# A change to a kernel

A Trainium2 kernel in raw Bass. Each change is traced through the code before it is run; then its result is given, and at the end why.

## The inputs

From the reference program:

~~~python
kernel_name = 'mk_vit_tower_d2_tok_img1024_r4_e45bf7'
~~~

The reference program's inputs, by name, type and shape:

~~~text
x: float32 [32, 3, 96, 96]
L0_tok_W_lin: float32 [256, 768]
L0_tok_b_lin: float32 [256]
L0_tok_class_token: float32 [1, 1, 256]
L0_tok_position_embeddings: float32 [1, 37, 256]
L0_attn_wq: float32 [16, 64, 256]
L0_attn_wk: float32 [16, 64, 256]
L0_attn_wv: float32 [16, 64, 256]
L0_attn_wo: float32 [256, 1024]
L0_ffn_w1: float32 [256, 1024]
L0_ffn_b1: float32 [1024]
L0_ffn_w2: float32 [1024, 256]
L0_ffn_b2: float32 [256]
L1_attn_Wq: float32 [256, 1024]
L1_attn_Wk: float32 [256, 1024]
L1_attn_Wv: float32 [256, 1024]
L1_attn_Wo: float32 [1024, 256]
L1_attn_bo: float32 [256]
L1_ffn_gate_weight: float32 [8, 256]
L1_ffn_w1: float32 [8, 1024, 256]
L1_ffn_b1: float32 [8, 1024]
L1_ffn_w2: float32 [8, 256, 1024]
L1_ffn_b2: float32 [8, 256]
~~~

## The kernel

This version passes the check below. Parts that the changes do not touch are left out, as marked.

~~~python
from contextlib import ExitStack
import concourse.bass as bass
from concourse import mybir
F32 = mybir.dt.float32
F32R = mybir.dt.float32r
BF16 = mybir.dt.bfloat16
I32 = mybir.dt.int32
ALU = mybir.AluOpType
ACT = mybir.ActivationFunctionType
AX_X = mybir.AxisListType.X
P = 128
B, C, IMG, PATCH = 32, 3, 96, 16
SIDE = IMG // PATCH
TOK = SIDE * SIDE + 1
D = 256
KD = D // P
KF = C * PATCH * PATCH // P
HEADS, DH = 16, 64
HD = HEADS * DH
KO = HD // P
FF = 1024
KH = FF // P
E = 8
TOPK = 4 * 256 * 6
NLOG = B * TOK * E
GI = 3
GW = GI * TOK + 1
NG = -(-B // GI)
NTOK = [min(GI, B - g * GI) * TOK for g in range(NG)]
T = (NG - 1) * GW + NTOK[-1]
VLAG = 2
LAG = 3
GC = 3
CW = GC * GW
NC = -(-NG // GC)
CHUNKS = [(c * CW, min(CW, T - c * CW)) for c in range(NC)]
MW = 2 * -(-T // (2 * NC))
MCHUNKS = [(c * MW, min(MW, T - c * MW)) for c in range(NC)]
GROUPS = [list(range(c * GC, min((c + 1) * GC, NG))) for c in range(NC)]
QH = 4
NQ = HEADS // QH
QUADS = [(c, g, t) for c in range(NC) for g in GROUPS[c] for t in range(NQ)]
EPS = 1e-5
UNIT = 256.0
MAGIC = 1.5 * 2.0 ** 23
KNOT = 64.0
MAGIC_KNOT = MAGIC * KNOT
BL = 32
BIG = 3.4028234663852886e38
S_POS = 0
S_CLS = S_POS + KD * TOK
S_BLIN = S_CLS + KD
S_BO = S_BLIN + KD
# ... lines 54 to 57 left out
S_GATE = S_B2M + KD * E
S_END = S_GATE + KD * E
SPLITS = 4
NP = KH * NC // 2
PIECE = KD * 1024
WSLOTS = 4
def vit_tower(nc, x, w_lin, weights, small, ident_in, mask_in, b1_in, out):
    with ExitStack() as ctx:
        def sb(name, shape, dt=F32):
            return ctx.enter_context(nc.sbuf_tensor(name, shape, dt))
        def sem(name):
            return ctx.enter_context(nc.semaphore(name))
# ... lines 70 to 74 left out
        work = sb("work", [P, HEADS, CW])
        vbuf = sb("vbuf", [P, 2, HD])
        probs = sb("probs", [P, 4, QH * GW])
        probsT = sb("probsT", [P, 2, QH * GW])
# ... lines 79 to 89 left out
        identb = sb("identb", [P, P], BF16)
        maskb = sb("maskb", [P, 2, QH, GW], BF16)
# ... lines 92 to 94 left out
        c_knot0 = sb("c_knot0", [P, 1])
        c_knot1 = sb("c_knot1", [P, 1])
        negmax = sb("negmax", [P, 4 * QH])
        maxes = sb("maxes", [P, 4 * QH])
        sums = sb("sums", [P, 4 * QH])
        rsum = sb("rsum", [P, 4 * QH])
        count = sb("count", [P, 2])
# ... lines 102 to 110 left out
        bank = {n: ctx.enter_context(nc.psum_tensor(n, [P, 512], F32))
                for n in ("D0", "D1", "S0", "S1", "T0", "T1", "O0", "O1")}
        BD = [bank["D0"], bank["D1"]]
        BS = [bank["S0"], bank["S1"]]
        BT = [bank["T0"], bank["T1"]]
        BO = [bank["O0"], bank["O1"]]
        BH = BD + BS
        small_in = sem("small_in")
        mats_in = sem("mats_in")
        raw_in = [sem("raw_in0"), sem("raw_in1")]
        patch_in = [sem(f"patch_in{n}") for n in range(NC - 1)]
# ... lines 122 to 140 left out
        qk_act = [sem(f"qk_act{n}") for n in range(2)]
# ... lines 142 to 144 left out
        s_mm = [sem(f"s_mm{n}") for n in range(2)]
        s_max = [sem(f"s_max{n}") for n in range(2)]
        s_exp = [sem(f"s_exp{n}") for n in range(2)]
# ... lines 148 to 150 left out
        t_dve = [sem(f"t_dve{n}") for n in range(2)]
        o_mm = [sem(f"o_mm{n}") for n in range(2)]
        o_high = [sem(f"o_high{n}") for n in range(2)]
        o_low = [sem(f"o_low{n}") for n in range(2)]
# ... lines 155 to 188 left out
        FIRST_W = 1 + NC
        NSTART = FIRST_W + 1
        NPIECE = FIRST_W + len(weights)
        def piece_split(i):
            return (start_split, i + 1) if i < NSTART else (pool_split, i - NSTART + 1)
        def piece_place(i):
            if i == 0:
                return [wslot[:, WSLOTS - 1, k, 0:KF * D] for k in range(2)]
            if i < FIRST_W:
                c = i - 1
                return [hid[:, c % 2, k, 0:KF * CHUNKS[c][1]] for k in range(2)]
            return [wslot[:, (i - FIRST_W) % WSLOTS, k, :] for k in range(2)]
        def piece_raw(i):
            if 2 <= i <= 3:
                n = KF * CW
                return work[:, :, :].rearrange("p m n -> p (m n)")[:, (i - 2) * n:(i - 2) * n + piece_size(i)]
            if i == 4:
                return vbuf[:, :, :].rearrange("p s n -> p (s n)")[:, 0:piece_size(i)]
            return raw[:, (i if i < 2 else i - 3) % 2, 0:piece_size(i)]
        def landed(eng, i):
            if 2 <= i <= 4:
                eng.wait_ge(patch_in[i - 2], 16)
            else:
                k = i if i < 2 else i - 3
                eng.wait_ge(raw_in[k % 2], 16 * (k // 2 + 1))
        def piece_size(i):
            return KF * D if i == 0 else KF * CHUNKS[i - 1][1] if i < FIRST_W else PIECE
# ... lines 216 to 226 left out
        W_QKVO = [0, 6]
        W_FF, W_MOE = 4, 10
        def weight(j, k, width):
            return wslot[:, j % WSLOTS, k, :].rearrange("p (a n) -> p a n", n=width)
        def wait_weight(eng, j):
            eng.wait_ge(*piece_split(FIRST_W + j))
        def heads(t):
            return [2 * QH * (t // 2) + t % 2 + 2 * i for i in range(QH)]
        def cols(g):
            return slice(g * GW, g * GW + NTOK[g])
# ... lines 237 to 246 left out
        def ff_rows(p, k):
            c, m = 2 * p // KH, 2 * p % KH
            return hid[:, c % 2, k, :].rearrange("p (m n) -> p m n", n=CW)[:, m:m + 2, 0:CHUNKS[c][1]]
        def moe_add(pool, e, c, dc):
            a, w = MCHUNKS[c]
            j = (e * NC + c) * KD + dc
            pool.wait_ge(m_y, j + 1)
            if j >= KD * NC:
                pool.wait_ge(h_moe, j - KD * NC + 1)
            nc.gpsimd.tensor_tensor(h[:, dc, a:a + w], h[:, dc, a:a + w], moe_y(j)[:, 0:w],
                                    ALU.add).then_inc(h_moe, 1)
        def moe_first(pool, j):
            c, dc = j // KD, j % KD
            a, w = MCHUNKS[c]
            pool.wait_ge(gb_act, c + 1)
            pool.wait_ge(m_y, j + 1)
            y = moe_y0(j)[:, 0:w]
            nc.gpsimd.tensor_tensor(y, y, moe_gate(0, c)[:, 0:w], ALU.mult).then_inc(y0_gated, 1)
            pool.wait_ge(y0_gated, j + 1)
            nc.gpsimd.tensor_tensor(h[:, dc, a:a + w], h[:, dc, a:a + w], y, ALU.add).then_inc(h_moe, 1)
        def moe_y0(j):
            return vbuf[:, j // 3, j % 3 * CW:(j % 3 + 1) * CW] if j < 6 else probs[:, j - 6, 0:CW]
        def moe_g(s):
            return work[:, s % 4, :]
        def moe_y(j):
            return work[:, 4 + j % 4, :]
        def moe_gate(e, c):
            return work[:, 8 + (e % 2) * NC + c, :]
        def heads_out(k, c, t, a, nt):
            m = QH * (t // 2)
            return hid[:, c % 2, k, :].rearrange("p (m n) -> p m n", n=CW)[:, m:m + QH, a:a + nt]
        def out_pair(pair, nt):
            return BO[pair % 2][:, 0:QH * GW].rearrange("p (m n) -> p m n", n=GW)[:, :, 0:nt]
        def quads(c):
            mine = [q for q in range(len(QUADS)) if QUADS[q][0] == c]
            tail = LAG + VLAG
            n = 2 * KO // tail
            steps = [(q, None, ()) for q in mine]
            for k in range(tail):
                ms = range(k * n, (k + 1) * n if k < tail - 1 else 2 * KO) if c + 1 < NC else ()
                steps.append((mine[-1] + 1 + k, k, ms))
            return mine, steps
        def qk_sides(l, c):
            if c == 0:
                sides = [(2 * l, i) for i in range(2 - l, NC)]
                return {5 * k: v for k, v in enumerate(sides)}, {5 * k + 4: v for k, v in enumerate(sides)}
            if c == 1:
                return {}, {}
            return {2 * KO - 4: (2 * l + 1, c - 2)}, {2 * KO - 1: (2 * l + 1, c - 2)}
        block = ctx.enter_context(nc.Block())
        @block.sync
        def _(sp):
            for i in range(NPIECE):
# ... lines 300 to 311 left out
                if 0 < i < FIRST_W:
                    dst = dst.rearrange("p (k n) -> p k n", k=KF)
                sp.dma_start(dst, src).then_inc(patch_in[i - 2] if 2 <= i <= 4 else raw_in[(i if i < 2 else i - 3) % 2], 16)
                if i == 1:
                    sp.dma_start(prm[:, :], small).then_inc(small_in, 16)
# ... lines 317 to 334 left out
            def split(i):
                pool.wait_ge(high_ready, i + 1)
                high, low = piece_place(i)
                nc.gpsimd.tensor_tensor(low, piece_raw(i), high.bitcast(F32), ALU.subtract).then_inc(pool_split, 1)
            def split_part(i, k):
                pool.wait_ge(high_ready, i + 1)
                high, low = piece_place(i)
                sl = slice(k * PIECE // SPLITS, (k + 1) * PIECE // SPLITS)
                nc.gpsimd.tensor_tensor(low[:, sl], piece_raw(i)[:, sl], high.bitcast(F32)[:, sl],
                                        ALU.subtract).then_inc(pool_split if k == SPLITS - 1 else pool_part, 1)
# ... lines 345 to 393 left out
        def _(pe):
            def hidden(slot, kk, a, w):
                return [hid[:, slot, k, kk * CW + a:kk * CW + a + w] for k in range(2)]
            def normed(kk, sl):
                return [xn[:, k, kk, sl] for k in range(2)]
# ... lines 399 to 409 left out
            NORMED = [h_set, h_attn[0], h_ff, h_attn[1]]
            def mean(n, c):
                a, w = CHUNKS[c]
                pe.wait_ge(NORMED[n], KD * (c + 1))
                if c >= 1:
                    pe.wait_ge(ln_xc[n], c)
                for k in range(KD):
                    mm = pe.matmul(BT[0][:, 0:w], mean_w[:, :], h[:, k, a:a + w],
                                   start=(k == 0), stop=(k == KD - 1))
                mm.then_inc(ln_mean[n], 1)
            def variance(n, c):
                a, w = CHUNKS[c]
                pe.wait_ge(ln_sq[n], c + 1)
                if c >= 1:
                    pe.wait_ge(ln_out[n], c)
                for k in range(KD):
                    mm = pe.matmul(BT[1][:, 0:w], mean_w[:, :], sq[:, k, 0:w],
                                   start=(k == 0), stop=(k == KD - 1))
                mm.then_inc(ln_var[n], 1)
            def attention(l, n):
                q_w, k_w, v_w, o_w = (W_QKVO[l] + i for i in range(4))
                def project_qk(c, ms):
                    if not ms:
                        return
                    a, w = CHUNKS[c]
                    means, variances = qk_sides(l, c)
                    if 0 in ms:
                        pe.wait_ge(ln_out[n], c + 1)
                    for m in ms:
                        j = 2 * KO * c + m
                        wj = (q_w, k_w)[m // KO]
                        if c == 0 and m % KO == 0:
                            wait_weight(pe, wj)
                        if m >= 4:
                            pe.wait_ge(qk_act[l], j - 3)
                        elif m < 2 and c >= 1:
                            pe.wait_ge((v_act, v_dve)[m][l], GROUPS[c - 1][-1] + 1)
                        elif c >= 1:
                            pe.wait_ge(s_exp[l], QH * (quads(c - 1)[0][-1] + m - 2))
                        elif m < 2 and l == 0:
                            pe.wait_ge(h_set, KD * (NC - 1) + m + 1)
                        elif l == 1 and c == 0:
                            pe.wait_ge(ff_t, KH * NC - 3 + m)
                        mc = m % KO
                        split_products(pe, BH[m % 4][:, 0:w],
                                       lambda i: [weight(wj, k, HD)[:, i, mc * P:(mc + 1) * P] for k in range(2)],
                                       lambda i: normed(i, slice(a, a + w)), KD, qk_mm[l])
                        if m in means:
                            if c >= 1:
                                pe.wait_ge(t_dve[l], quads(c - 1)[0][-1] + 1)
                            mean(*means[m])
                        if m in variances:
                            variance(*variances[m])
                def project_v(g):
                    if g == 0:
                        wait_weight(pe, v_w)
                    c = g // GC
                    for half in range(2):
                        if g == 0:
                            pe.wait_ge(qk_act[l], 2 * KO - 3 + half)
                        elif g % GC == 0:
                            pe.wait_ge(h_attn[l], KD * (c - 1) + half + 1)
                        else:
                            pe.wait_ge((v_act, v_dve)[half][l], g)
                        split_products(pe, BD[half][0:NTOK[g], :],
                                       lambda i: normed(i, cols(g)),
                                       lambda i: [weight(v_w, k, HD)[:, i, half * 512:(half + 1) * 512]
                                                  for k in range(2)], KD, v_mm[l])
                def scores(q):
                    c, g, t = QUADS[q]
                    nt, a = NTOK[g], g * GW - CHUNKS[c][0]
                    if q == 0:
                        pe.wait_ge(masks, 2)
                        pe.wait_ge(mats_in, 64)
                    if t == 0 and g % GC == 0:
                        pe.wait_ge(qk_act[l], 2 * KO * (c + 1))
                    if q >= 2:
                        pe.wait_ge(s_exp[l], QH * (q - 1))
                    bank4 = BS[q % 2][0:nt, 0:QH * GW].rearrange("p (h n) -> p h n", h=QH)[:, :, 0:nt]
                    pe.matmul(bank4, identb[0:nt, 0:nt], maskb[0:nt, l, :, 0:nt], start=True, stop=False,
                              skip_group_check=True)
                    r = DH * (t % 2)
                    for i, hd in enumerate(heads(t)):
                        mm = pe.matmul(BS[q % 2][0:nt, i * GW:i * GW + nt],
                                       work[r:r + DH, hd // 2, a:a + nt], work[r:r + DH, KO + hd // 2, a:a + nt],
                                       start=False, stop=(i == QH - 1), skip_group_check=True)
                    mm.then_inc(s_mm[l], 1)
                def transposes(q):
                    c, g, t = QUADS[q]
                    nt = NTOK[g]
                    pe.wait_ge(p_norm[l], q + 1)
                    if t == 0 and g % GC == 0 and qk_sides(l, c)[0]:
                        norm, chunk = list(qk_sides(l, c)[0].values())[-1]
                        pe.wait_ge(ln_out[norm], chunk + 1)
                    if q >= 2:
                        pe.wait_ge(t_dve[l], q - 1)
                    for i in range(QH):
                        mm = pe.transpose(BT[q % 2][0:nt, i * GW:i * GW + nt],
                                          probs[0:nt, q % 4, i * GW:i * GW + nt], ident[0:nt, 0:nt])
                    mm.then_inc(t_mm[l], 1)
                def values(q):
                    c, g, t = QUADS[q]
                    nt = NTOK[g]
                    pe.wait_ge(t_dve[l], q + 1)
                    if t == 0:
                        pe.wait_ge(v_act[l], g + 1)
                        pe.wait_ge(v_dve[l], g + 1)
                    if q >= 4:
                        pe.wait_ge(o_low[l], q // 2 - 1)
                    r = DH * (t % 2)
                    for i, hd in enumerate(heads(t)):
                        mm = pe.matmul(BO[q // 2 % 2][r:r + DH, i * GW:i * GW + nt],
                                       vbuf[0:nt, g % 2, hd * DH:(hd + 1) * DH],
                                       probsT[0:nt, q % 2, i * GW:i * GW + nt], start=True, stop=True,
                                       skip_group_check=True)
                    mm.then_inc(o_mm[l], 1)
                def project_out(c):
                    a, w = CHUNKS[c]
                    if c == 0:
                        wait_weight(pe, o_w)
                    pe.wait_ge(o_low[l], NQ // 2 * (GROUPS[c][-1] + 1))
                    for dc in range(KD):
                        if c + 1 < NC:
                            pe.wait_ge(qk_act[l], 2 * KO * (c + 2) - 3 + dc)
                        else:
                            pe.wait_ge((v_act, v_dve)[dc][l], NG)
                        split_products(pe, BD[dc][:, 0:w],
                                       lambda i: [weight(o_w, k, D)[:, i, dc * P:(dc + 1) * P] for k in range(2)],
                                       lambda i: hidden(c % 2, i, 0, w), KO, out_mm[l])
                project_qk(0, range(2 * KO))
                project_v(0)
                for c in range(NC):
                    mine, steps = quads(c)
                    for q, k, ms in steps:
                        project_qk(c + 1, ms)
                        if q in mine:
                            scores(q)
                            if q % NQ == 0 and q > 0:
                                project_v(q // NQ)
                        if q - LAG in mine:
                            transposes(q - LAG)
                        if q - LAG - VLAG in mine:
                            values(q - LAG - VLAG)
                    if c == NC - 1:
                        pe.wait_ge(t_dve[l], len(QUADS))
                        mean(2 * l + 1, NC - 2)
                    project_out(c)
# ... lines 557 to 611 left out
            def router():
                pe.wait_ge(params, 5)
                for g in range(NG):
                    pe.wait_ge(ln_out[3], g // GC + 1)
                    split_products(pe, BO[0][0:NTOK[g], g * E:(g + 1) * E],
                                   lambda i: normed(i, cols(g)),
                                   lambda i: [gateR[:, k, i * E:(i + 1) * E] for k in range(2)], KD,
                                   log_mm)
            def sum_counts(i):
                pe.wait_ge(cnt_ready, i + 1)
                pe.matmul(BT[1][:, 0:1], mean_w[:, :], count[:, i % 2:i % 2 + 1], start=True,
                          stop=True).then_inc(cnt_mm, 1)
# ... lines 624 to 690 left out
        def _(act):
            def high_part(i):
                landed(act, i)
                if place_free(i):
                    act.wait_ge(*place_free(i))
                nc.scalar.activation(piece_place(i)[0], piece_raw(i), ACT.Copy).then_inc(high_ready, 1)
# ... lines 697 to 700 left out
            def square(n, c):
                w = CHUNKS[c][1]
                act.wait_ge(ln_xc[n], c + 1)
                if c >= 1:
                    act.wait_ge(ln_var[n], c)
                nc.scalar.activation(sq[:, :, 0:w], xc[:, :, 0:w], ACT.Square).then_inc(ln_sq[n], 1)
            def inv_root(n, c):
                w = CHUNKS[c][1]
                act.wait_ge(ln_var[n], c + 1)
                if c >= 1:
                    act.wait_ge(ln_out[n], c)
                nc.scalar.activation(rt[:, 0:w], BT[1][:, 0:w], ACT.Ln,
                                     bias=c_eps[:, 0:1]).then_inc(ln_ln[n], 1)
                act.wait_ge(ln_ln[n], c + 1)
                nc.scalar.activation(rs[:, 0:w], rt[:, 0:w], ACT.Exp, scale=-0.5).then_inc(ln_rs[n], 1)
            def attention(l):
                def move_q(c, ms):
                    if not ms:
                        return
                    w = CHUNKS[c][1]
                    means, variances = qk_sides(l, c)
                    for m in ms:
                        act.wait_ge(qk_mm[l], 2 * KO * c + m + 1)
                        nc.scalar.activation(work[:, m, 0:w], BH[m % 4][:, 0:w], ACT.Copy).then_inc(qk_act[l], 1)
                        if l == 0 and c == 0 and m == 7:
                            high_part(FIRST_W + 3)
                        if m - 1 in means:
                            square(*means[m - 1])
                        if c == 0 and m in variances:
                            inv_root(*variances[m])
                def move_v(g):
                    act.wait_ge(v_mm[l], 2 * g + 1)
                    if g >= 2:
                        act.wait_ge(o_mm[l], NQ * (g - 1))
                    nc.scalar.activation(vbuf[0:NTOK[g], g % 2, 0:512], BD[0][0:NTOK[g], :],
                                         ACT.Copy).then_inc(v_act[l], 1)
                def exps(q):
                    c, g, t = QUADS[q]
                    nt = NTOK[g]
                    act.wait_ge(s_max[l], q + 1)
                    if q >= 4:
                        act.wait_ge(t_mm[l], q - 3)
                    for i in range(QH):
                        k = QH * (q % 4) + i
                        nc.scalar.activation(probs[0:nt, q % 4, i * GW:i * GW + nt],
                                             BS[q % 2][0:nt, i * GW:i * GW + nt], ACT.Exp,
                                             bias=negmax[0:nt, k:k + 1], scale=DH ** -0.5,
                                             accum_out=sums[0:nt, k:k + 1]).then_inc(s_exp[l], 1)
                def high_out(pair):
                    c, g, t = QUADS[2 * pair]
                    nt, a = NTOK[g], g * GW - CHUNKS[c][0]
                    act.wait_ge(o_mm[l], 2 * pair + 2)
                    if c >= 2:
                        act.wait_ge(out_mm[l], KD * (c - 1))
                    nc.scalar.activation(heads_out(0, c, t, a, nt), out_pair(pair, nt),
                                         ACT.Copy).then_inc(o_high[l], 1)
                move_q(0, range(2 * KO))
                move_v(0)
                for c in range(NC):
                    mine, steps = quads(c)
                    if c == NC - 1:
                        high_part(FIRST_W + W_QKVO[l] + 4)
                        high_part(FIRST_W + W_QKVO[l] + 5)
                    for q, k, ms in steps:
                        move_q(c + 1, ms)
                        if q in mine:
                            exps(q)
                            if q % NQ == 0 and q > 0:
                                move_v(q // NQ)
                        if q - LAG - VLAG in mine and (q - LAG - VLAG) % 2:
                            high_out((q - LAG - VLAG) // 2)
                    if c + 1 < NC:
                        for side in qk_sides(l, c + 1)[1].values():
                            inv_root(*side)
                square(2 * l + 1, NC - 2)
# ... lines 776 to 783 left out
            def ff_load(s):
                v = ff_bufs(s // 2)[0][:, s % 2, :]
                act.wait_ge(ff1_mm, s + 1)
                if s // 2 >= 3:
                    act.wait_ge(ff_z, s // 2 - 2)
                nc.scalar.activation(v, BH[s % 4][:, 0:CHUNKS[s // KH][1]], ACT.Identity,
                                     bias=c_magic[:, 0:1], scale=UNIT).then_inc(ff_t, 1)
            def ff_distance(p):
                v, a, y1, y0 = ff_bufs(p)
                act.wait_ge(ff_t, 2 * p + 2)
                if p >= 3:
                    act.wait_ge(ff_q, p - 2)
                nc.scalar.activation(a, v, ACT.Abs, bias=c_magic[:, 1:2]).then_inc(ff_abs, 1)
            def ff_knots(p):
                v, a, y1, y0 = ff_bufs(p)
                act.wait_ge(ff_knot, p + 1)
                if p >= 3:
                    act.wait_ge(ff_hid, 2 * (p - 2))
                nc.scalar.activation(y0, y1, ACT.Gelu, bias=c_knot0[:, 0:1], scale=-1.0 / UNIT).then_inc(ff_y0, 1)
                act.wait_ge(ff_frac, p + 1)
                act.wait_ge(ff_y0, p + 1)
                nc.scalar.activation(y1, y1, ACT.Gelu, bias=c_knot1[:, 0:1], scale=-1.0 / UNIT).then_inc(ff_y1, 1)
            def ff_high(p):
                c = 2 * p // KH
                act.wait_ge(ff_z, p + 1)
                if c >= 2:
                    act.wait_ge(ff2_mm, KD * (c - 1))
                nc.scalar.activation(ff_rows(p, 0), ff_bufs(p)[3], ACT.Identity,
                                     bias=c_magic[:, 1:2]).then_inc(ff_hi, 1)
# ... lines 813 to 835 left out
            def spread(e):
                for c, (a, w) in enumerate(MCHUNKS):
                    j = e * NC + c
                    act.wait_ge(gb_mm, j + 1)
                    if e >= 2:
                        act.wait_ge(m_y, KD * ((e - 2) * NC + c + 1))
                    nc.scalar.activation(moe_gate(e, c)[:, 0:w], BT[j % 2][:, 0:w], ACT.Copy).then_inc(gb_act, 1)
# ... lines 843 to 861 left out
        def _(dve):
            done = [0]
            def tick(ins):
                done[0] += 1
                ins.then_inc(dve_line, 1)
                return done[0]
            def link(ins):
                dve.wait_ge(dve_line, tick(ins))
# ... lines 870 to 882 left out
            def low_part(i):
                dve.wait_ge(high_ready, i + 1)
                high, low = piece_place(i)
                nc.vector.tensor_tensor(low, piece_raw(i), high.bitcast(F32), ALU.subtract).then_inc(start_split, 1)
# ... lines 887 to 897 left out
            def center(n, c):
                a, w = CHUNKS[c]
                dve.wait_ge(ln_mean[n], c + 1)
                if c >= 1:
                    dve.wait_ge(ln_out[n], c)
                elif n >= 1:
                    dve.wait_ge(ln_out[n - 1], NC)
                mean = BT[0][:, 0:w].rearrange("p (a n) -> p a n", a=1).to_broadcast([P, KD, w])
                nc.vector.tensor_tensor(xc[:, :, 0:w], h[:, :, a:a + w], mean,
                                        ALU.subtract).then_inc(ln_xc[n], 1)
            def finish(n, c):
                a, w = CHUNKS[c]
                dve.wait_ge(ln_rs[n], c + 1)
                r, t = rs[:, 0:w], rt[:, 0:w]
                link(nc.vector.tensor_tensor(t, r, r, ALU.mult))
                link(nc.vector.scalar_tensor_tensor(t, BT[1][:, 0:w], EPS, t, ALU.add, ALU.mult))
                link(nc.vector.tensor_scalar(t, t, -0.5, 1.5, ALU.mult, ALU.add))
                link(nc.vector.tensor_tensor(r, t, r, ALU.mult))
                x2 = xc[:, :, 0:w]
                rb = rs[:, 0:w].rearrange("p (a n) -> p a n", a=1).to_broadcast([P, KD, w])
                link(nc.vector.tensor_tensor(x2, x2, rb, ALU.mult))
                link(nc.vector.tensor_copy(xn[:, 0, :, a:a + w], x2))
                nc.vector.tensor_tensor(xn[:, 1, :, a:a + w], x2, xn[:, 0, :, a:a + w].bitcast(F32),
                                        ALU.subtract).then_inc(ln_out[n], 1)
# ... lines 922 to 931 left out
            def prepare():
                dve.wait_ge(mats_in, 64)
                nc.vector.tensor_copy(identb[:, :], ident[:, :]).then_inc(masks, 1)
                for l in range(2):
                    for i in range(QH):
                        ins = nc.vector.tensor_copy(maskb[:, l, i, :], maskf[:, l, :])
                ins.then_inc(masks, 1)
                dve.wait_ge(emb_mm, KD * NC)
                nc.vector.memset(
                    hid[:, :, :, :].rearrange("p s k (m n) -> p (s k m) n", n=GW)[:, :, GW - 1:GW].bitcast(F32), 0.0)
                dve.wait_ge(consts, 8)
                for row in (0, BL):
                    nc.vector.tensor_copy(b1r[row:row + 1, :], b1row[row:row + 1, :]).then_inc(b1_ready, 1)
                dve.wait_ge(b1_ready, 2)
                low = b1r[BL:BL + 1, :]
                nc.vector.tensor_tensor(low, b1row[BL:BL + 1, :], low.bitcast(F32), ALU.subtract).then_inc(b1_ready, 1)
            def attention(l):
                def move_v(g):
                    dve.wait_ge(v_mm[l], 2 * g + 2)
                    if g >= 2:
                        dve.wait_ge(o_mm[l], NQ * (g - 1))
                    nc.vector.tensor_copy(vbuf[0:NTOK[g], g % 2, 512:HD], BD[1][0:NTOK[g], :]).then_inc(v_dve[l], 1)
                def row_max(q):
                    c, g, t = QUADS[q]
                    nt = NTOK[g]
                    dve.wait_ge(s_mm[l], q + 1)
                    k = QH * (q % 4)
                    link(nc.vector.tensor_reduce(
                        maxes[0:nt, k:k + QH],
                        BS[q % 2][0:nt, 0:QH * GW].rearrange("p (h n) -> p h n", h=QH)[:, :, 0:nt], AX_X, ALU.max))
                    nc.vector.tensor_scalar(negmax[0:nt, k:k + QH], maxes[0:nt, k:k + QH], -DH ** -0.5, None,
                                            ALU.mult).then_inc(s_max[l], 1)
                def invert_sums(q):
                    c, g, t = QUADS[q]
                    nt, k = NTOK[g], QH * (q % 4)
                    dve.wait_ge(s_exp[l], QH * (q + 1))
                    nc.vector.reciprocal(rsum[0:nt, k:k + QH], sums[0:nt, k:k + QH]).then_inc(s_inv[l], 1)
                def move_t(q):
                    c, g, t = QUADS[q]
                    nt = NTOK[g]
                    dve.wait_ge(t_mm[l], q + 1)
                    if q >= 2:
                        dve.wait_ge(o_mm[l], q - 1)
                    nc.vector.tensor_copy(
                        probsT[0:nt, q % 2, :].rearrange("p (h n) -> p h n", h=QH)[:, :, 0:nt],
                        BT[q % 2][0:nt, 0:QH * GW].rearrange("p (h n) -> p h n", h=QH)[:, :, 0:nt],
                    ).then_inc(t_dve[l], 1)
                def low_out(pair):
                    c, g, t = QUADS[2 * pair]
                    nt, a = NTOK[g], g * GW - CHUNKS[c][0]
                    dve.wait_ge(o_high[l], pair + 1)
                    nc.vector.tensor_tensor(heads_out(1, c, t, a, nt), out_pair(pair, nt),
                                            heads_out(0, c, t, a, nt).bitcast(F32),
                                            ALU.subtract).then_inc(o_low[l], 1)
                def add_out(c):
                    a, w = CHUNKS[c]
                    for dc in range(KD):
                        dve.wait_ge(out_mm[l], KD * c + dc + 1)
                        if l == 0:
                            ins = nc.vector.tensor_tensor(h[:, dc, a:a + w], BD[dc][:, 0:w], h[:, dc, a:a + w],
                                                          ALU.add)
                        else:
                            ins = nc.vector.scalar_tensor_tensor(
                                h[:, dc, a:a + w], BD[dc][:, 0:w], prm[:, S_BO + dc:S_BO + dc + 1],
                                h[:, dc, a:a + w], ALU.add, ALU.add)
                        ins.then_inc(h_attn[l], 1)
# ... lines 998 to 1001 left out
                    prepare()
                move_v(0)
                for c in range(NC):
                    mine, steps = quads(c)
                    sides = list(qk_sides(l, c + 1)[0].values()) if c + 1 < NC else []
                    for q, k, ms in steps:
                        if q in mine:
                            row_max(q)
                        if q - LAG in mine:
                            move_t(q - LAG)
                        if q - 1 in mine:
                            invert_sums(q - 1)
                        if q in mine and q % NQ == 0 and q > 0:
                            move_v(q // NQ)
                        if sides and k == LAG + VLAG - 1:
                            center(*sides[0])
                        if q - LAG - VLAG in mine and (q - LAG - VLAG) % 2:
                            low_out((q - LAG - VLAG) // 2)
                    for side in sides:
                        finish(*side)
                    if c == NC - 1:
# ... lines 1023 to 1025 left out
            def ff_find(p):
# ... lines 1027 to 1032 left out
                nc.vector.scalar_tensor_tensor(a, kn, MAGIC_KNOT, a, ALU.subtract, ALU.subtract).then_inc(ff_frac, 1)
                nc.vector.tensor_scalar(v, v, MAGIC, None, ALU.max).then_inc(ff_pos, 1)
            def ff_interp(p):
                v, a, dy, y0 = ff_bufs(p)
                dve.wait_ge(ff_lin, p + 1)
                nc.vector.scalar_tensor_tensor(y0, y0, KNOT, a, ALU.mult, ALU.subtract).then_inc(ff_q, 1)
            def ff_round(p):
                v, a, dy, y0 = ff_bufs(p)
                dve.wait_ge(ff_q, p + 1)
                dve.wait_ge(ff_pos, p + 1)
                nc.vector.scalar_tensor_tensor(y0, y0, UNIT / KNOT, v, ALU.mult, ALU.add).then_inc(ff_z, 1)
            def ff_low(p):
                dve.wait_ge(ff_hi, p + 1)
                nc.vector.scalar_tensor_tensor(ff_rows(p, 1), ff_bufs(p)[3], MAGIC, ff_rows(p, 0).bitcast(F32),
                                               ALU.subtract, ALU.subtract).then_inc(ff_hid, 2)
# ... lines 1048 to 1078 left out
            attention(1)
            finish(3, 2)
            center(3, 3)
            dve.wait_ge(o_mm[1], len(QUADS))
            for t, value in ((logits, BIG), (keys, BIG), (gates, 0.0)):
                last = tick(nc.vector.memset(t, value))
            dve.wait_ge(dve_line, last)
            full = (NG - 1) * E
            def start_search():
                dve.wait_ge(log_mm, NG)
                link(nc.vector.tensor_copy(logits[0:NTOK[0], 0:full], BO[0][0:NTOK[0], 0:full]))
                link(nc.vector.tensor_copy(logits[0:NTOK[-1], full:], BO[0][0:NTOK[-1], full:NG * E]))
                link(nc.vector.memset(found[:, :], 0))
# ... lines 1092 to 1137 left out
            def moe_out(e, c):
                for dc in range(KD):
                    moe_out1(e, c, dc)
# ... lines 1141 to 1178 left out
    def rows(a):
        k = a.shape[0] // P
        return a.reshape(k, P, -1).transpose(1, 0, 2).reshape(P, -1)
# ... lines 1182 to 1208 left out
def kernel(**inputs):
# ... lines 1210 to 1213 left out
    args = {n: nc.dram_tensor(n, a.shape, F32, kind="ExternalInput").ap() for n, a in arrays.items()}
    out = nc.dram_tensor("out", (P, KD, T), F32, kind="ExternalOutput").ap()
# ... lines 1216 to 1223 left out
~~~

## The check

Each version is built for the chip and then run in the instruction-level simulator with its race detector on. The run must end, and the outputs must be finite and agree with the reference within bounds. A version can fail by a data race, a semaphore race, a deadlock, NaN or inf, wrong values, a read of memory that it has not written, or a refusal by the build. The simulator fills memory that was never written with NaN and refuses most reads of bytes that still belong to an earlier tile.

## Change 1, to the kernel above

~~~diff
--- before.py
+++ after.py
@@ -28,8 +28,6 @@
 NG = -(-B // GI)
 NTOK = [min(GI, B - g * GI) * TOK for g in range(NG)]
 T = (NG - 1) * GW + NTOK[-1]
-VLAG = 2
-LAG = 3
 GC = 3
 CW = GC * GW
 NC = -(-NG // GC)
@@ -40,6 +38,9 @@
 QH = 4
 NQ = HEADS // QH
 QUADS = [(c, g, t) for c in range(NC) for g in GROUPS[c] for t in range(NQ)]
+NU = NQ // 2
+PAIRS = [(c, g, u) for c in range(NC) for g in GROUPS[c] for u in range(NU)]
+TAIL = 2
 EPS = 1e-5
 UNIT = 256.0
 MAGIC = 1.5 * 2.0 ** 23
@@ -95,7 +96,6 @@
         c_knot0 = sb("c_knot0", [P, 1])
         c_knot1 = sb("c_knot1", [P, 1])
         negmax = sb("negmax", [P, 4 * QH])
-        maxes = sb("maxes", [P, 4 * QH])
         sums = sb("sums", [P, 4 * QH])
         rsum = sb("rsum", [P, 4 * QH])
         count = sb("count", [P, 2])
@@ -115,6 +115,7 @@
         BT = [bank["T0"], bank["T1"]]
         BO = [bank["O0"], bank["O1"]]
         BH = BD + BS
+        BSCORE = BS + [BO[1]]
         small_in = sem("small_in")
         mats_in = sem("mats_in")
         raw_in = [sem("raw_in0"), sem("raw_in1")]
@@ -272,20 +273,20 @@
             return work[:, 4 + j % 4, :]
         def moe_gate(e, c):
             return work[:, 8 + (e % 2) * NC + c, :]
-        def heads_out(k, c, t, a, nt):
-            m = QH * (t // 2)
+        def heads_out(k, c, u, a, nt):
+            m = QH * u
             return hid[:, c % 2, k, :].rearrange("p (m n) -> p m n", n=CW)[:, m:m + QH, a:a + nt]
-        def out_pair(pair, nt):
-            return BO[pair % 2][:, 0:QH * GW].rearrange("p (m n) -> p m n", n=GW)[:, :, 0:nt]
-        def quads(c):
-            mine = [q for q in range(len(QUADS)) if QUADS[q][0] == c]
-            tail = LAG + VLAG
-            n = 2 * KO // tail
-            steps = [(q, None, ()) for q in mine]
-            for k in range(tail):
-                ms = range(k * n, (k + 1) * n if k < tail - 1 else 2 * KO) if c + 1 < NC else ()
-                steps.append((mine[-1] + 1 + k, k, ms))
+        def out_pair(nt):
+            return BO[0][:, 0:QH * GW].rearrange("p (m n) -> p m n", n=GW)[:, :, 0:nt]
+        def pairs(c):
+            mine = [u for u in range(len(PAIRS)) if PAIRS[u][0] == c]
+            n = 2 * KO // TAIL
+            steps = [(u, ()) for u in mine]
+            for k in range(TAIL):
+                steps.append((mine[-1] + 1 + k, range(k * n, (k + 1) * n) if c + 1 < NC else ()))
             return mine, steps
+        def score_bank(q):
+            return BSCORE[q % 3]
         def qk_sides(l, c):
             if c == 0:
                 sides = [(2 * l, i) for i in range(2 - l, NC)]
@@ -445,7 +446,7 @@
                         elif m < 2 and c >= 1:
                             pe.wait_ge((v_act, v_dve)[m][l], GROUPS[c - 1][-1] + 1)
                         elif c >= 1:
-                            pe.wait_ge(s_exp[l], QH * (quads(c - 1)[0][-1] + m - 2))
+                            pe.wait_ge(s_exp[l], QH * (2 * pairs(c - 1)[0][-1] + m - 2))
                         elif m < 2 and l == 0:
                             pe.wait_ge(h_set, KD * (NC - 1) + m + 1)
                         elif l == 1 and c == 0:
@@ -456,7 +457,7 @@
                                        lambda i: normed(i, slice(a, a + w)), KD, qk_mm[l])
                         if m in means:
                             if c >= 1:
-                                pe.wait_ge(t_dve[l], quads(c - 1)[0][-1] + 1)
+                                pe.wait_ge(t_dve[l], 2 * pairs(c - 1)[0][-1] + 2)
                             mean(*means[m])
                         if m in variances:
                             variance(*variances[m])
@@ -475,24 +476,27 @@
                                        lambda i: normed(i, cols(g)),
                                        lambda i: [weight(v_w, k, HD)[:, i, half * 512:(half + 1) * 512]
                                                   for k in range(2)], KD, v_mm[l])
-                def scores(q):
-                    c, g, t = QUADS[q]
+                def scores(u):
+                    c, g, half = PAIRS[u]
                     nt, a = NTOK[g], g * GW - CHUNKS[c][0]
-                    if q == 0:
+                    if u == 0:
                         pe.wait_ge(masks, 2)
                         pe.wait_ge(mats_in, 64)
-                    if t == 0 and g % GC == 0:
+                    if half == 0 and g % GC == 0:
                         pe.wait_ge(qk_act[l], 2 * KO * (c + 1))
-                    if q >= 2:
-                        pe.wait_ge(s_exp[l], QH * (q - 1))
-                    bank4 = BS[q % 2][0:nt, 0:QH * GW].rearrange("p (h n) -> p h n", h=QH)[:, :, 0:nt]
-                    pe.matmul(bank4, identb[0:nt, 0:nt], maskb[0:nt, l, :, 0:nt], start=True, stop=False,
-                              skip_group_check=True)
-                    r = DH * (t % 2)
-                    for i, hd in enumerate(heads(t)):
-                        mm = pe.matmul(BS[q % 2][0:nt, i * GW:i * GW + nt],
-                                       work[r:r + DH, hd // 2, a:a + nt], work[r:r + DH, KO + hd // 2, a:a + nt],
-                                       start=False, stop=(i == QH - 1), skip_group_check=True)
+                    if u >= 1:
+                        pe.wait_ge(s_exp[l], QH * (2 * u - 1))
+                    for r in range(2):
+                        bank4 = score_bank(2 * u + r)[0:nt, 0:QH * GW].rearrange("p (h n) -> p h n", h=QH)[:, :, 0:nt]
+                        pe.matmul(bank4, identb[0:nt, 0:nt], maskb[0:nt, l, :, 0:nt], start=True, stop=False,
+                                  skip_group_check=True)
+                    for i in range(QH):
+                        for r in range(2):
+                            m = QH * half + i
+                            rows = slice(r * DH, (r + 1) * DH)
+                            mm = pe.matmul(score_bank(2 * u + r)[0:nt, i * GW:i * GW + nt],
+                                           work[rows, m, a:a + nt], work[rows, KO + m, a:a + nt],
+                                           start=False, stop=(i == QH - 1), skip_group_check=True)
                     mm.then_inc(s_mm[l], 1)
                 def transposes(q):
                     c, g, t = QUADS[q]
@@ -507,27 +511,28 @@
                         mm = pe.transpose(BT[q % 2][0:nt, i * GW:i * GW + nt],
                                           probs[0:nt, q % 4, i * GW:i * GW + nt], ident[0:nt, 0:nt])
                     mm.then_inc(t_mm[l], 1)
-                def values(q):
-                    c, g, t = QUADS[q]
+                def values(u):
+                    c, g, half = PAIRS[u]
                     nt = NTOK[g]
-                    pe.wait_ge(t_dve[l], q + 1)
-                    if t == 0:
+                    pe.wait_ge(t_dve[l], 2 * u + 2)
+                    if half == 0:
                         pe.wait_ge(v_act[l], g + 1)
                         pe.wait_ge(v_dve[l], g + 1)
-                    if q >= 4:
-                        pe.wait_ge(o_low[l], q // 2 - 1)
-                    r = DH * (t % 2)
-                    for i, hd in enumerate(heads(t)):
-                        mm = pe.matmul(BO[q // 2 % 2][r:r + DH, i * GW:i * GW + nt],
-                                       vbuf[0:nt, g % 2, hd * DH:(hd + 1) * DH],
-                                       probsT[0:nt, q % 2, i * GW:i * GW + nt], start=True, stop=True,
-                                       skip_group_check=True)
+                    if u >= 1:
+                        pe.wait_ge(o_low[l], u)
+                    for i in range(QH):
+                        for r in range(2):
+                            hd = 2 * (QH * half + i) + r
+                            mm = pe.matmul(BO[0][r * DH:(r + 1) * DH, i * GW:i * GW + nt],
+                                           vbuf[0:nt, g % 2, hd * DH:(hd + 1) * DH],
+                                           probsT[0:nt, r, i * GW:i * GW + nt], start=True, stop=True,
+                                           skip_group_check=True)
                     mm.then_inc(o_mm[l], 1)
                 def project_out(c):
                     a, w = CHUNKS[c]
                     if c == 0:
                         wait_weight(pe, o_w)
-                    pe.wait_ge(o_low[l], NQ // 2 * (GROUPS[c][-1] + 1))
+                    pe.wait_ge(o_low[l], NU * (GROUPS[c][-1] + 1))
                     for dc in range(KD):
                         if c + 1 < NC:
                             pe.wait_ge(qk_act[l], 2 * KO * (c + 2) - 3 + dc)
@@ -539,17 +544,18 @@
                 project_qk(0, range(2 * KO))
                 project_v(0)
                 for c in range(NC):
-                    mine, steps = quads(c)
-                    for q, k, ms in steps:
+                    mine, steps = pairs(c)
+                    for u, ms in steps:
                         project_qk(c + 1, ms)
-                        if q in mine:
-                            scores(q)
-                            if q % NQ == 0 and q > 0:
-                                project_v(q // NQ)
-                        if q - LAG in mine:
-                            transposes(q - LAG)
-                        if q - LAG - VLAG in mine:
-                            values(q - LAG - VLAG)
+                        if u in mine:
+                            scores(u)
+                        if u - 2 in mine:
+                            values(u - 2)
+                        if u in mine and u % NU == 0 and u > 0:
+                            project_v(u // NU)
+                        if u - 1 in mine:
+                            transposes(2 * (u - 1))
+                            transposes(2 * (u - 1) + 1)
                     if c == NC - 1:
                         pe.wait_ge(t_dve[l], len(QUADS))
                         mean(2 * l + 1, NC - 2)
@@ -721,7 +727,8 @@
                     means, variances = qk_sides(l, c)
                     for m in ms:
                         act.wait_ge(qk_mm[l], 2 * KO * c + m + 1)
-                        nc.scalar.activation(work[:, m, 0:w], BH[m % 4][:, 0:w], ACT.Copy).then_inc(qk_act[l], 1)
+                        nc.scalar.activation(work[:, m, 0:w], BH[m % 4][:, 0:w], ACT.Copy,
+                                             scale=DH ** -0.5 if m < KO else 1.0).then_inc(qk_act[l], 1)
                         if l == 0 and c == 0 and m == 7:
                             high_part(FIRST_W + 3)
                         if m - 1 in means:
@@ -731,7 +738,7 @@
                 def move_v(g):
                     act.wait_ge(v_mm[l], 2 * g + 1)
                     if g >= 2:
-                        act.wait_ge(o_mm[l], NQ * (g - 1))
+                        act.wait_ge(o_mm[l], NU * (g - 1))
                     nc.scalar.activation(vbuf[0:NTOK[g], g % 2, 0:512], BD[0][0:NTOK[g], :],
                                          ACT.Copy).then_inc(v_act[l], 1)
                 def exps(q):
@@ -743,32 +750,34 @@
                     for i in range(QH):
                         k = QH * (q % 4) + i
                         nc.scalar.activation(probs[0:nt, q % 4, i * GW:i * GW + nt],
-                                             BS[q % 2][0:nt, i * GW:i * GW + nt], ACT.Exp,
-                                             bias=negmax[0:nt, k:k + 1], scale=DH ** -0.5,
+                                             score_bank(q)[0:nt, i * GW:i * GW + nt], ACT.Exp,
+                                             bias=negmax[0:nt, k:k + 1],
                                              accum_out=sums[0:nt, k:k + 1]).then_inc(s_exp[l], 1)
-                def high_out(pair):
-                    c, g, t = QUADS[2 * pair]
+                def high_out(u):
+                    c, g, half = PAIRS[u]
                     nt, a = NTOK[g], g * GW - CHUNKS[c][0]
-                    act.wait_ge(o_mm[l], 2 * pair + 2)
+                    act.wait_ge(o_mm[l], u + 1)
                     if c >= 2:
                         act.wait_ge(out_mm[l], KD * (c - 1))
-                    nc.scalar.activation(heads_out(0, c, t, a, nt), out_pair(pair, nt),
+                    nc.scalar.activation(heads_out(0, c, half, a, nt), out_pair(nt),
                                          ACT.Copy).then_inc(o_high[l], 1)
                 move_q(0, range(2 * KO))
                 move_v(0)
                 for c in range(NC):
-                    mine, steps = quads(c)
+                    mine, steps = pairs(c)
                     if c == NC - 1:
                         high_part(FIRST_W + W_QKVO[l] + 4)
                         high_part(FIRST_W + W_QKVO[l] + 5)
-                    for q, k, ms in steps:
+                    for u, ms in steps:
                         move_q(c + 1, ms)
-                        if q in mine:
-                            exps(q)
-                            if q % NQ == 0 and q > 0:
-                                move_v(q // NQ)
-                        if q - LAG - VLAG in mine and (q - LAG - VLAG) % 2:
-                            high_out((q - LAG - VLAG) // 2)
+                        if u in mine:
+                            exps(2 * u)
+                        if u - 2 in mine:
+                            high_out(u - 2)
+                        if u in mine:
+                            exps(2 * u + 1)
+                            if u % NU == 0 and u > 0:
+                                move_v(u // NU)
                     if c + 1 < NC:
                         for side in qk_sides(l, c + 1)[1].values():
                             inv_root(*side)
@@ -949,18 +958,17 @@
                 def move_v(g):
                     dve.wait_ge(v_mm[l], 2 * g + 2)
                     if g >= 2:
-                        dve.wait_ge(o_mm[l], NQ * (g - 1))
+                        dve.wait_ge(o_mm[l], NU * (g - 1))
                     nc.vector.tensor_copy(vbuf[0:NTOK[g], g % 2, 512:HD], BD[1][0:NTOK[g], :]).then_inc(v_dve[l], 1)
                 def row_max(q):
                     c, g, t = QUADS[q]
                     nt = NTOK[g]
-                    dve.wait_ge(s_mm[l], q + 1)
+                    dve.wait_ge(s_mm[l], q // 2 + 1)
                     k = QH * (q % 4)
-                    link(nc.vector.tensor_reduce(
-                        maxes[0:nt, k:k + QH],
-                        BS[q % 2][0:nt, 0:QH * GW].rearrange("p (h n) -> p h n", h=QH)[:, :, 0:nt], AX_X, ALU.max))
-                    nc.vector.tensor_scalar(negmax[0:nt, k:k + QH], maxes[0:nt, k:k + QH], -DH ** -0.5, None,
-                                            ALU.mult).then_inc(s_max[l], 1)
+                    nc.vector.tensor_reduce(
+                        negmax[0:nt, k:k + QH],
+                        score_bank(q)[0:nt, 0:QH * GW].rearrange("p (h n) -> p h n", h=QH)[:, :, 0:nt], AX_X, ALU.max,
+                        negate=True).then_inc(s_max[l], 1)
                 def invert_sums(q):
                     c, g, t = QUADS[q]
                     nt, k = NTOK[g], QH * (q % 4)
@@ -971,17 +979,17 @@
                     nt = NTOK[g]
                     dve.wait_ge(t_mm[l], q + 1)
                     if q >= 2:
-                        dve.wait_ge(o_mm[l], q - 1)
+                        dve.wait_ge(o_mm[l], q // 2)
                     nc.vector.tensor_copy(
                         probsT[0:nt, q % 2, :].rearrange("p (h n) -> p h n", h=QH)[:, :, 0:nt],
                         BT[q % 2][0:nt, 0:QH * GW].rearrange("p (h n) -> p h n", h=QH)[:, :, 0:nt],
                     ).then_inc(t_dve[l], 1)
-                def low_out(pair):
-                    c, g, t = QUADS[2 * pair]
+                def low_out(u):
+                    c, g, half = PAIRS[u]
                     nt, a = NTOK[g], g * GW - CHUNKS[c][0]
-                    dve.wait_ge(o_high[l], pair + 1)
-                    nc.vector.tensor_tensor(heads_out(1, c, t, a, nt), out_pair(pair, nt),
-                                            heads_out(0, c, t, a, nt).bitcast(F32),
+                    dve.wait_ge(o_high[l], u + 1)
+                    nc.vector.tensor_tensor(heads_out(1, c, half, a, nt), out_pair(nt),
+                                            heads_out(0, c, half, a, nt).bitcast(F32),
                                             ALU.subtract).then_inc(o_low[l], 1)
                 def add_out(c):
                     a, w = CHUNKS[c]
@@ -1002,21 +1010,25 @@
                     prepare()
                 move_v(0)
                 for c in range(NC):
-                    mine, steps = quads(c)
+                    mine, steps = pairs(c)
                     sides = list(qk_sides(l, c + 1)[0].values()) if c + 1 < NC else []
-                    for q, k, ms in steps:
-                        if q in mine:
-                            row_max(q)
-                        if q - LAG in mine:
-                            move_t(q - LAG)
-                        if q - 1 in mine:
-                            invert_sums(q - 1)
-                        if q in mine and q % NQ == 0 and q > 0:
-                            move_v(q // NQ)
-                        if sides and k == LAG + VLAG - 1:
+                    for u, ms in steps:
+                        if u in mine:
+                            row_max(2 * u)
+                            row_max(2 * u + 1)
+                            invert_sums(2 * u)
+                        if u - 1 in mine:
+                            move_t(2 * (u - 1))
+                        if u - 2 in mine:
+                            low_out(u - 2)
+                        if u - 1 in mine:
+                            move_t(2 * (u - 1) + 1)
+                        if u in mine:
+                            invert_sums(2 * u + 1)
+                            if u % NU == 0 and u > 0:
+                                move_v(u // NU)
+                        if sides and u == mine[-1] + TAIL:
                             center(*sides[0])
-                        if q - LAG - VLAG in mine and (q - LAG - VLAG) % 2:
-                            low_out((q - LAG - VLAG) // 2)
                     for side in sides:
                         finish(*side)
                     if c == NC - 1:
~~~

### Trace

1. Hunks in order.
 - Constants: `VLAG`, `LAG` removed; `NU = 2`, `PAIRS`, `TAIL = 2` added.
 - `maxes` removed. `BSCORE = BS + [BO[1]]` makes O1 a third score bank.
 - `heads_out`, `out_pair` re-indexed: O0 only. `quads` becomes `pairs`; `score_bank(q)` is q % 3.
 - `project_qk`: the `s_exp` and `t_dve` thresholds restated.
 - PE `scores`, `values`: one call per pair, so `s_mm` and `o_mm` rise once per pair. `project_out`'s `o_low` count restated with `NU`; the PE loop reordered.
 - ACT: `move_q` scales Q; `move_v`, `exps`, `high_out` and the loop changed.
 - DVE: `row_max` negates in the reduce; `move_v`, `move_t`, `low_out` and the loop changed, including the place of `center`.

2. Numbers. NG = 11, GW = 112, KO = 8, NC = 4. `QUADS` has 44 entries and `PAIRS` 22: chunk 0 holds pairs 0-5, chunk 1 6-11, chunk 2 12-17, chunk 3 18-21. Quad q = 2u + r, with t = 2·half + r. Old `hd // 2` was 4(t // 2) + i with row offset 64(t % 2); the new `m = QH * half + i` with `rows` gives the same operands.

3. Is a score bank rewritten too soon? `scores(u)` waits `s_exp >= QH * (2 * u - 1)`, so quads 0..2u-2 are finished. Its banks were last held by quads 2u-3 and 2u-2. At u = 1, quad 3 takes S0 from quad 0 and quad 2 takes O1. At u = 21, quads 42 and 43 follow 39 and 40. The threshold covers both banks.

4. Could the two row tiles collide? In each interleaved pair, r = 0 writes `score_bank(2u)` and r = 1 writes `score_bank(2u + 1)`, always different banks. The Trainium skill's PSUM page names different row tiles in one bank as the conflict; two banks avoid that. Matmuls complete in program order, so the increment on the last one covers both quads. Each bank is opened by its own `start=True` mask matmul.

5. Does the tail projection overwrite live scores? For chunk 1, m = 2 (S0) waits for QH·10, so quads 0..9 are done, and S0's last quad is 9. m = 3 (S1) waits for QH·11, and S1's last quad is 10. Chunk 2 gives 22 and 23 against quads 21 and 22. Chunk 3 gives 34 and 35 against 33 and 34. Twelve quads per chunk is a multiple of three, so the thresholds fit.

6. Values and their buffers. `values(u)` waits `t_dve >= 2 * u + 2` and `o_low >= u`. Column halves of O0 lie in disjoint quadrants. `move_t(q)` waits `o_mm >= q // 2`, so the previous pair's read of both `probsT` slots is complete. `move_v(g)` waits for 2(g-1) pairs, exactly groups 0..g-2. These recounts agree with per-pair increments.

7. Softmax. DH ** -0.5 is 0.125, a power of two, so scaling Q is exact. The mask is now added unscaled, so its effect in the exponent grows eightfold; its values are not printed. `negmax` slot q % 4 is rewritten only after `s_mm`, whose scores waited for quads up to 2u-2, which covers q-4. The reduce result goes straight to `s_max`, with no DVE read-after-write left to link.

8. Steady-state order, step u = 3: PE issues scores(3), values(1), transposes 4 and 5. ACT runs exps(6), high_out(1), exps(7). DVE runs row_max 6 and 7, invert 6, move_t(4), low_out(1), move_t(5), invert 7. move_t(4) needs `o_mm >= 2`, values(1), which PE issued before transposes. low_out(1) needs high_out(1), which follows exps(6) only. exps(6) needs `t_mm >= 3`, met at step 2. No cycle appears inside a chunk.

9. Tail steps need their own trace. For c = 1, `mine` is 6..11, and the tail steps are u = 12 with ms 0..7 and u = 13 with ms 8..15. `qk_sides(0, 2)` returns means {12: (1, 0)} and variances {15: (1, 0)}. Thus `sides` is non-empty on DVE.

10. ACT at u = 13: `move_q(c + 1, ms)` comes first. At m = 13, `if m - 1 in means: square(*means[m - 1])` executes `square(1, 0)`, which begins `act.wait_ge(ln_xc[n], c + 1)`, that is `ln_xc[1] >= 1`. Only after `move_q` returns does the loop reach `if u - 2 in mine: high_out(u - 2)`, here `high_out(11)`.

11. DVE at u = 13: `u - 2 = 11` is in `mine`, so `low_out(11)` runs and begins `dve.wait_ge(o_high[l], u + 1)`, that is `o_high >= 12`. Then comes `if sides and u == mine[-1] + TAIL: center(*sides[0])`. The printed source of `ln_xc` is `center`, and `center(1, 0)` stands behind `low_out(11)` in the same in-order queue.

12. Can `o_high` reach 12 otherwise? `high_out` increments once per pair, and pairs 0..10 give 11. The twelfth increment is behind `square(1, 0)` on ACT. So ACT waits for DVE's `center`, and DVE waits for ACT's `high_out(11)`: a closed cycle.

13. Does PE break it? At u = 13 it issues `project_qk(2, 8..15)`, with `mean(1, 0)` after m = 12 and `variance(1, 0)` after m = 15. `variance` waits `ln_sq`, which `square` would raise. `values(11)` stands after that, so `o_mm >= 12` for `high_out(11)` is also missing. PE joins the cycle. In the old DVE loop `center` stood before `low_out`, which kept this chain open; the move closed it.

14. Chunk 0's tail escapes: `qk_sides(l, 1)` returns two empty dicts, so there is no square and no center. The first stop is therefore layer 0, c = 1.

15. A second count was left behind. After `attention(1)` the DVE still has `dve.wait_ge(o_mm[1], len(QUADS))`, which is 44. `values` now increments `o_mm` once per pair, 22 in all, so this wait could not be met either. By contrast `t_dve[l]` still rises per quad, so `pe.wait_ge(t_dve[l], len(QUADS))` agrees.

16. Left-out lines (`normalise`, `embed`, `ff_out`, `split_products`) are not judged; whether any uses a removed name or O1 is not visible.

17. Weighing: the cycle in steps 10-13 follows from queue order alone and holds on every schedule, in layer 0. The 44-against-22 count is an independent later hang. No race was found on the printed path before it. The forecast is that the run stops with ACT, DVE and PE waiting on one another.

Verdict before the run: it deadlocks (chance of passing: 2 in 100).

### Result

The version deadlocked.

~~~text
DeadlockException: Deadlock detected!
simulate(): machine quiescent with 34 timeline(s) still parked — deadlock:
  core 0 I-10895: parked on SemWait { wait: SyncWait { sync_type: semaphore, id: 172, ant_name: Some("o_high0"), wait_mode: sem_ge_imm, wait_value: Some(12), wait_reg: None }, receive_overhead_ns: 7 }
  core 0 I-1735: parked on SemWait { wait: SyncWait { sync_type: semaphore, id: 127, ant_name: Some("ln_sq1"), wait_mode: sem_ge_imm, wait_value: Some(1), wait_reg: None }, receive_overhead_ns: 29 }
  core 0 I-188: parked on SemWait { wait: SyncWait { sync_type: semaphore, id: 162, ant_name: Some("s_inv0"), wait_mode: sem_ge_imm, wait_value: Some(25), wait_reg: None }, receive_overhead_ns: 35 }
[cut]
~~~

## Trying a fix

Steps 10 to 13 found it: `o_high0` wanting 12 is DVE's `low_out(11)` ahead of `center(1, 0)`, and `ln_sq1` wanting 1 is PE's `variance(1, 0)`. The rest is cut. Step 15's 44 against 22 needs mending too.

~~~diff
--- before.py
+++ after.py
@@ -1020,4 +1020,6 @@
                         if u - 1 in mine:
                             move_t(2 * (u - 1))
+                        if sides and u == mine[-1] + TAIL:
+                            center(*sides[0])
                         if u - 2 in mine:
                             low_out(u - 2)
@@ -1028,6 +1030,4 @@
                             if u % NU == 0 and u > 0:
                                 move_v(u // NU)
-                        if sides and u == mine[-1] + TAIL:
-                            center(*sides[0])
                     for side in sides:
                         finish(*side)
@@ -1092,5 +1092,5 @@
             finish(3, 2)
             center(3, 3)
-            dve.wait_ge(o_mm[1], len(QUADS))
+            dve.wait_ge(o_mm[1], len(PAIRS))
             for t, value in ((logits, BIG), (keys, BIG), (gates, 0.0)):
                 last = tick(nc.vector.memset(t, value))
~~~

At u = 13 `center(1, 0)` needs only `mean(1, 0)`, whose `t_dve` count of 24 is met at u = 12. `square`, `variance`, `values(11)`, `high_out(11)` and `low_out(11)` then follow; chunk 2's tail has the same order. The later wait becomes 22, the exact total of `o_mm[1]`. What remains is the left-out code, which may hold an old `o_mm` count or a use of O1, and the stronger mask. These weigh little against the closed cycle. Chance of passing: 88 in 100.

The patched version passed the check.

The run confirms that the program ends and agrees with the reference; the patched version was not run on a chip, and neither of its two changes was tested alone. It cures the fault and keeps the change's pairing. `center` could stand anywhere ahead of `low_out` in that step.

The forecast's "needs only `mean(1, 0)`" is false: `center(1, 0)` also waits on `dve.wait_ge(ln_out[n - 1], NC)`, which asks `ln_out[0]` for 4.

"The rest is cut" is false too: a third wait is printed, `s_inv0` for 25. That count comes from `invert_sums(24)`, which DVE would issue only in chunk 2, behind the stuck `low_out(11)`.

## Why change 1 failed

An in-order queue must issue the producer of a semaphore before any wait whose release depends on that producer. The rule comes from the code's waits and from the Trainium skill's PSUM page, which states strict FIFO queues for ScalarE and VectorE. Before the change, `center` stood ahead of `low_out` in the last tail step.

The second rule: a wait may ask for no more than its increments supply. One `o_mm` increment per quad protected `len(QUADS)` before. A chip would hang as well, by the same waits; not run.

The trace in hindsight. The verdict was right, and steps 9 to 13 decided it. Step 15's second fault was real by count, but the failing run stopped before that line, so that hang was never seen. The patched version asks `len(PAIRS)`. Step 16 left omitted lines unjudged, and step 7 left the mask's size open. The patch touches neither, and the passing result settles both for the check.

To carry over. When a loop's calls are reordered across in-order engine queues, trace the tail steps too, and check that no engine's producer of a semaphore stands behind a wait which that semaphore's consumer must first release. When increments become one per pair, recount every wait on them, including those after the loop.
